# A change to a kernel

A Trainium2 kernel in Tile for eight cores. Each change is traced through the code before it is run; then its result is given, and at the end why.

## The inputs

From the reference program:

~~~python
kernel_name = 'mk_recurrent_d1_jaxref_r8_b58ba0'
_drawn_inputs = setup_float32
def setup_float32(seed: int=0):
    np.random.seed(seed)
    _w = jnp.asarray
    def _L0_attn_setup():
        import jax, jax.numpy as jnp
        import numpy as np
        EMBED_DIM = 256
        NUM_HEADS = 32
        HEAD_DIM = EMBED_DIM // NUM_HEADS
        BATCH = 2
        SEQ_LEN = 256
        key = jax.random.key(0)
        ks = jax.random.split(key, 5)
        scale = 1.0 / np.sqrt(EMBED_DIM)
        x = jax.random.normal(ks[0], (BATCH, SEQ_LEN, EMBED_DIM), dtype=jnp.float32)
        Wq = jax.random.normal(ks[1], (EMBED_DIM, EMBED_DIM), dtype=jnp.float32) * scale
        Wk = jax.random.normal(ks[2], (EMBED_DIM, EMBED_DIM), dtype=jnp.float32) * scale
        Wv = jax.random.normal(ks[3], (EMBED_DIM, EMBED_DIM), dtype=jnp.float32) * scale
        Wo = jax.random.normal(ks[4], (EMBED_DIM, EMBED_DIM), dtype=jnp.float32) * scale
        return {'x': x, 'Wq': Wq, 'Wk': Wk, 'Wv': Wv, 'Wo': Wo}
    _L0_attn_in = _L0_attn_setup()
    def _L0_ffn_setup():
        import jax, jax.numpy as jnp
        import numpy as np
        N_GROUP = 8
        TOPK_GROUP = 3
        TOP_K = 6
        ROUTED_SCALE = 1.0
        key = jax.random.key(0)
        ks = jax.random.split(key, 8)
        B, S, H, I, E = (2, 256, 256, 128, 32)
        SI = 2 * I
        s = 0.02
        return {'hidden_states': jax.random.normal(ks[0], (B, S, H), jnp.float32), 'gate_weight': jax.random.normal(ks[1], (E, H), jnp.float32) * s, 'w1': jax.random.normal(ks[2], (E, I, H), jnp.float32) * s, 'w2': jax.random.normal(ks[3], (E, H, I), jnp.float32) * s, 'w3': jax.random.normal(ks[4], (E, I, H), jnp.float32) * s, 'sw1': jax.random.normal(ks[5], (SI, H), jnp.float32) * s, 'sw2': jax.random.normal(ks[6], (H, SI), jnp.float32) * s, 'sw3': jax.random.normal(ks[7], (SI, H), jnp.float32) * s}
    _L0_ffn_in = _L0_ffn_setup()
    _d = {'L0_attn_x': _L0_attn_in['x'], 'L0_attn_Wq': _L0_attn_in['Wq'], 'L0_attn_Wk': _L0_attn_in['Wk'], 'L0_attn_Wv': _L0_attn_in['Wv'], 'L0_attn_Wo': _L0_attn_in['Wo'], 'L0_ffn_gate_weight': _L0_ffn_in['gate_weight'], 'L0_ffn_w1': _L0_ffn_in['w1'], 'L0_ffn_w2': _L0_ffn_in['w2'], 'L0_ffn_w3': _L0_ffn_in['w3'], 'L0_ffn_sw1': _L0_ffn_in['sw1'], 'L0_ffn_sw2': _L0_ffn_in['sw2'], 'L0_ffn_sw3': _L0_ffn_in['sw3']}
    _x0 = _d['L0_attn_x']
    _d['L0_attn_x'] = jax.random.normal(jax.random.fold_in(jax.random.key(0), 1), (8, 512, 256), dtype=_x0.dtype)
    del _x0
    return _d
def setup_float32(seed=0):
    import zlib
    import numpy as np
    out = dict(_drawn_inputs(seed))
    spreads = {}
    factors = {'L0_attn_Wq': 7.196,
     'L0_attn_Wk': 7.267,
     'L0_attn_Wv': 7.167,
     'L0_attn_Wo': 7.189,
     'L0_ffn_gate_weight': 8.0,
     'L0_ffn_w1': 8.0,
     'L0_ffn_w2': 8.0,
     'L0_ffn_w3': 8.0,
     'L0_ffn_sw1': 7.606,
     'L0_ffn_sw2': 7.551,
     'L0_ffn_sw3': 7.53}
    for name, (base, spread) in spreads.items():
        noise = np.random.default_rng([zlib.crc32(name.encode()), seed]).standard_normal(out[name].shape)
        drawn = base * np.exp(spread * noise) if base else spread * noise
        out[name] = jnp.asarray(drawn.astype(out[name].dtype))
    for name, factor in factors.items():
        out[name] = (out[name] * factor).astype(out[name].dtype)
    return out
def setup_inputs():
    return {k: jnp.asarray(v).astype(jnp.bfloat16) for k, v in setup_float32(0).items()}
~~~

## The kernel

This version passes the check below. Lines that stand in the diff are not repeated here, as marked.

~~~python
import numpy as np
# ... lines 2 to 8 stand in the diff
ALU = mybir.AluOpType
ACT = mybir.ActivationFunctionType
X = mybir.AxisListType.X
GROUPS = [list(range(8))]
ALL = ("core_a", "core_b", "hbm")
# ... lines 14 to 22 stand in the diff
        "L0_attn_Wv": (ALL, None),
# ... lines 24 to 29 stand in the diff
        _body(tc, nc, ins, outs[0])
def _body(tc, nc, ins, out):
    from contextlib import ExitStack
    x_d = ins["L0_attn_x"]
    act = nc.scalar.activation
    ISC = float(1.0 / np.sqrt(8.0))
    V, P_, T = nc.vector, nc.gpsimd, nc.tensor
    with ExitStack() as st:
        sb = st.enter_context(tc.sbuf_pool(name="sb", bufs=1))
        wk = st.enter_context(tc.sbuf_pool(name="wk", bufs=3))
        dr = st.enter_context(tc.tile_pool(name="dr", bufs=1, space=bass.MemoryType.DRAM))
        ps_m = st.enter_context(tc.psum_pool(name="ps_m", bufs=2))
        ps_h = st.enter_context(tc.psum_pool(name="ps_h", bufs=2))
        ps_y = st.enter_context(tc.psum_pool(name="ps_y", bufs=2))
        def S(name, shape, dt=BF):
            return sb.tile(shape, dt, name=name)
        gw = S("gw", [32, 256])
        xb = S("xb", [128, 4, 256])
        w1n = S("w1n", [128, 4, 256])
        w3n = S("w3n", [128, 4, 256])
        w2n = S("w2n", [128, 4, 2, 128])
        wq, wkk, wo = [S(n, [128, 2, 256]) for n in ("wq", "wkk", "wo")]
        sw1, sw3, sw2, wv = [S(n, [32, 256]) for n in ("sw1", "sw3", "sw2", "wv")]
        ones = S("ones", [128, 128])
        ident = S("ident", [128, 128])
        identr = S("identr", [128, 128], F32R)
        zer = S("zer", [128, 256])
        scr = S("scr", [128, 1], F32)
        epst = S("epst", [128, 1], F32)
        wsend = S("wsend", [128, 4, 768])
        wa0 = S("wa0", [128, 8, 512])
        wb0 = S("wb0", [128, 8, 256])
        wall = [None] + [S(f"wall{c}", [128, 8, 768]) for c in range(1, 4)]
# ... lines 63 to 79 stand in the diff
            for e in range(a, b):
                ld(out=w2n[:, e], in_=w2v[:, e])
        def ldk(t, key):
            ld(out=t[:], in_=ins[key].rearrange("(k p) f -> p k f", p=128))
        ldw(ld, 0, 1)
        ldk(wkk, "L0_attn_Wk")
        ldk(wq, "L0_attn_Wq")
        ldw(ld, 1, 2)
# ... lines 88 to 100 stand in the diff
        wps = ps_m.tile([128, 256], F32, name="wps", tag="m")
        def warm(n, wps):
            for _ in range(n):
                T.matmul(wps[:], zer[:, 0:128], zer[:], start=True, stop=True)
        warm(10, wps)
        rr = [0]
        def hp(shape, dt, name):
            rr[0] += 1
            k = rr[0] % 3
            if k == 0:
                return ps_m.tile(shape, dt, name=name, tag="m")
            return ps_h.tile(shape, dt, name=name, tag=("h1", "h3")[k - 1])
        def cp(eng, o, i):
            if eng is nc.scalar:
                eng.copy(out=o, in_=i)
            else:
                eng.tensor_copy(out=o, in_=i)
        def transposes(blocks, dst, eng, name, alloc=None):
            n = len(blocks)
            w = blocks[0].shape[0]
            p = (alloc or hp)([128, n, w], BF, name)
            for q, b in enumerate(blocks):
                T.transpose(p[:, q, :], b, ident[:w, :w])
            cp(eng, dst, p[:])
        def mp(shape, dt, name):
            return ps_m.tile(shape, dt, name=name, tag="m")
        def yp(shape, dt, name):
            return ps_y.tile(shape, dt, name=name, tag="y")
        gT = S("gT", [128, 2, 32])
        xrT = S("xrT", [128, 2, 512])
        for k in range(2):
            transposes([xb[:, j, k * 128 : (k + 1) * 128] for j in range(4)],
                       xrT[:, k, :].rearrange("p (j t) -> p j t", j=4), nc.scalar, f"xrp{k}")
            if k == 0:
                transposes([gw[:, q * 128 : (q + 1) * 128] for q in range(2)], gT[:], nc.scalar, "gTp")
        st6 = S("st6", [128, 4, 6], F32)
        mv = S("mv", [128, 4, 2], F32)
        for j in range(4):
            V.bn_stats(out=st6[:, j, :], in_=xb[:, j, :])
        for j in range(4):
            V.bn_aggr(out=mv[:, j, :], in_=st6[:, j, :])
        rstd = S("rstd", [128, 4], F32)
        std = S("std", [128, 4], F32)
        act(out=std[:], in_=mv[:, :, 1], func=ACT.Sqrt, bias=epst[:])
        def wblocks(c):
# ... lines 146 to 159 stand in the diff
            if c == 5:
                P_.tensor_copy(out=shT[:].rearrange("p q (r i) -> p q r i", r=8),
                               in_=sall[:].rearrange("p r q i -> p q r i"))
        xc = S("xc", [128, 3, 256], F32)
        P_.tensor_tensor(out=xc[:], in0=xb[:, 1:4, :], in1=mv[:, 1:4, 0:1].to_broadcast([128, 3, 256]),
                         op=ALU.subtract)
        b0 = wblocks(0)
        transposes(b0[:4], wsend[:, 0, 0:512].rearrange("p (q i) -> p q i", q=4), nc.vector, "wp0a")
        transposes(b0[4:], wsend[:, 0, 512:768].rearrange("p (q i) -> p q i", q=2), nc.scalar, "wp0b")
        act(out=scr[:], in_=scr[:], func=ACT.Exp)
        wsendout(0)
        wsendout(4)
        lg_ps = hp([128, 5, 32], F32, "lg_ps")
        for k in range(2):
            T.matmul(lg_ps[:, 4, :], ones[:], gT[:, k, :], start=(k == 0), stop=(k == 1))
        for j in range(4):
            for k in range(2):
                T.matmul(lg_ps[:, j, :], xrT[:, k, j * 128 : (j + 1) * 128], gT[:, k, :],
                         start=(k == 0), stop=(k == 1))
        w1_ps = yp([128, 6, 128], BF, "w1_ps")
        for q, b in enumerate(wblocks(1)):
            T.transpose(w1_ps[:, q, :], b, ident[:])
        s_ps = mp([128, 8, 32], BF, "ssp")
        for q in range(8):
# ... lines 184 to 190 stand in the diff
        mg = S("mg", [128, 4, 32], F32)
# ... lines 192 to 239 stand in the diff
        den = S("den", [128, 4], F32)
# ... lines 241 to 278 stand in the diff
            for eb in range(2):
                for k in range(2):
                    T.matmul(M_ps[:, eb, :], G[:, k, eb * 128 : (eb + 1) * 128], wk32[:, k, :],
                             start=(k == 0), stop=(k == 1))
            cp(nc.scalar, M[:], M_ps[:])
        def e_S():
            S_ps = yp([128, 2, 256], F32, "S_ps")
            for eb in range(2):
                for k in range(2):
                    T.matmul(S_ps[:, eb, :], wq32[:, k, eb * 128 : (eb + 1) * 128], M[:, k, :],
                             start=(k == 0), stop=(k == 1))
            V.tensor_reduce(out=smax[:], in_=S_ps[:], axis=X, op=ALU.max)
            V.tensor_scalar(out=smax[:], in0=smax[:], scalar1=-ISC, scalar2=None, op0=ALU.mult)
            att["S"] = S_ps
        def e_exp():
            S_ps = att["S"]
# ... lines 295 to 385 stand in the diff
        def e_wos():
            V.reciprocal(out=zrow[:], in_=zrow[:])
            for eb in range(2):
                V.tensor_scalar(out=wos[:, eb, :], in0=wo[:, eb, :], scalar1=zrow[:, eb : eb + 1],
                                scalar2=None, op0=ALU.mult)
        def e_P():
            P_ps = mp([128, 2, 256], F32, "P_ps")
            for fb in range(2):
                for k in range(2):
                    T.matmul(P_ps[:, fb, :], A[:, k, fb * 128 : (fb + 1) * 128], wos[:, k, :],
                             start=(k == 0), stop=(k == 1))
            cp(nc.scalar, P[:], P_ps[:])
        def e_R():
            R_ps = mp([128, 2, 256], F32, "R_ps")
            for eb in range(2):
                for k in range(2):
                    T.matmul(R_ps[:, eb, :], shT[:, 6 + k, eb * 128 : (eb + 1) * 128], P[:, k, :], start=(k == 0), stop=(k == 1))
            cp(nc.scalar, Rt[:], R_ps[:])
        def e_s(jp):
            s_ps = mp([128, 2, 256], F32, "s_ps")
            for jj in range(2):
                for k in range(2):
                    j = jp * 2 + jj
# ... lines 409 to 454 stand in the diff
~~~

## The check

Each version is built for the chip and then run in the instruction-level simulator with its race detector on. The run must end, and the outputs must be finite and agree with the reference within bounds. A version can fail by a data race, a semaphore race, a deadlock, NaN or inf, wrong values, a read of memory that it has not written, or a refusal by the build. The simulator fills memory that was never written with NaN and refuses most reads of bytes that still belong to an earlier tile. Tile gives a tile its slot at its first write; tiles of one tag take their slots in the order in which the code first writes them, while other ready work may be reordered; a deadlock over slots is found when the kernel is built.

## Change 1, to the kernel above

~~~diff
--- before.py
+++ after.py
@@ -2,7 +2,7 @@
 import concourse.bass as bass
 import concourse.tile as tile
 from concourse import mybir
-from concourse.masks import make_identity
+from concourse.masks import make_identity, make_upper_triangular
 BF = mybir.dt.bfloat16
 F32 = mybir.dt.float32
 F32R = mybir.dt.float32r
@@ -14,9 +14,6 @@
 def input_shard_spec():
     return {
         "L0_attn_x": (ALL, None, None),
-        "L0_ffn_w1": (ALL, None, None),
-        "L0_ffn_w2": (ALL, None, None),
-        "L0_ffn_w3": (ALL, None, None),
         "L0_ffn_sw1": (ALL, None),
         "L0_ffn_sw2": (ALL, None),
         "L0_ffn_sw3": (ALL, None),
@@ -24,6 +21,8 @@
     }
 ENG = mybir.EngineType
 NTANH = 3
+NDIRECT = 4
+CAP = 128
 def kernel(tc: tile.TileContext, ins: dict, outs: list) -> None:
     nc = tc.nc
     with tc.manual_schedule(engines={ENG.PE, ENG.Activation, ENG.DVE, ENG.Pool, ENG.SP}):
@@ -63,17 +62,17 @@
         ssend = S("ssend", [128, 8, 32])
         sall = S("sall", [128, 8, 8, 32])
         shT = S("shT", [128, 8, 256])
-        cebc = S("cebc", [128, 32, 512])
         s_sb = S("s_sb", [128, 4, 256])
-        pieces = [(0, 2), (2, 1), (3, 1)]
+        pieces = [(0, 2), (2, 2)]
         osb = [S(f"osb{i}", [128, n, 256]) for i, (j0, n) in enumerate(pieces)]
         oall = [S(f"oall{i}", [128, 8, n, 256]) for i, (j0, n) in enumerate(pieces)]
+        pid = nc.sync.partition_id()
         ld = nc.sync.dma_start
         nc.scalar.dma_start(out=gw[:], in_=ins["L0_ffn_gate_weight"][:, :])
         ld(out=xb[:], in_=x_d[0, :, :].rearrange("(p j) e -> p j e", j=4))
-        w1v = ins["L0_ffn_w1"].rearrange("e i h -> i e h")
-        w3v = ins["L0_ffn_w3"].rearrange("e i h -> i e h")
-        w2v = ins["L0_ffn_w2"].rearrange("e (k p) i -> p e k i", p=128)
+        w1v = ins["L0_ffn_w1"].rearrange("(c r) i h -> i r c h", r=8)[:, bass.ds(pid, 1)].rearrange("i r c h -> i (r c) h")
+        w3v = ins["L0_ffn_w3"].rearrange("(c r) i h -> i r c h", r=8)[:, bass.ds(pid, 1)].rearrange("i r c h -> i (r c) h")
+        w2v = ins["L0_ffn_w2"].rearrange("(c r) (k p) i -> p r c k i", r=8, p=128)[:, bass.ds(pid, 1)].rearrange("p r c k i -> p (r c) k i")
         def ldw(ld, a, b):
             ld(out=w1n[:, a:b], in_=w1v[:, a:b])
             ld(out=w3n[:, a:b], in_=w3v[:, a:b])
@@ -88,13 +87,17 @@
         ldw(ld, 2, 4)
         ldk(wo, "L0_attn_Wo")
         cc = st.enter_context(tc.collective(
-            replica_groups=GROUPS, shared_outs=[w[:] for w in [wa0, wb0, sall] + wall[1:] + oall], sems=10))
+            replica_groups=GROUPS, shared_outs=[w[:] for w in [wa0, wb0, sall] + wall[1:] + oall], sems=16))
         V.memset(zer[:], 0.0)
         V.memset(scr[:], 1.0)
         V.memset(ones[:], 1.0)
         V.memset(epst[:], 1e-5)
         act(out=scr[:], in_=scr[:], func=ACT.Sqrt)
         make_identity(nc, ident[:])
+        tri = S("tri", [128, 128])
+        make_upper_triangular(nc, tri[:], diag=False)
+        iota = S("iota", [128, 2, 128])
+        P_.iota(iota[:], pattern=[[1, 256]], base=0, channel_multiplier=0, allow_small_or_imprecise_dtypes=True)
         P_.tensor_copy(out=identr[:], in_=ident[:])
         for t, key in ((sw1, "L0_ffn_sw1"), (sw3, "L0_ffn_sw3"), (sw2, "L0_ffn_sw2"), (wv, "L0_attn_Wv")):
             nc.gpsimd.dma_start(out=t[:], in_=ins[key][:, :])
@@ -146,14 +149,17 @@
             b = [w1n[:, c, k * 128 : (k + 1) * 128] for k in range(2)]
             b += [w3n[:, c, k * 128 : (k + 1) * 128] for k in range(2)]
             return b + [w2n[:, c, k, :] for k in range(2)]
-        def weights(c, eng, alloc=None):
-            transposes(wblocks(c), wsend[:, c, :].rearrange("p (q i) -> p q i", q=6), eng, f"wp{c}", alloc)
+        def weights(c, eng, alloc=None, q0=0):
+            transposes(wblocks(c)[q0:], wsend[:, c, q0 * 128 :].rearrange("p (q i) -> p q i", i=128), eng, f"wp{c}", alloc)
         winc = [None] * 6
         def wsendout(c):
             dst, src = {0: (wa0, wsend[:, 0, 0:512]), 4: (wb0, wsend[:, 0, 512:768]),
                         5: (sall, ssend[:].rearrange("p q i -> p (q i)"))}.get(c) or (wall[c], wsend[:, c, :])
             d = dst[:].rearrange("p r q i -> p r (q i)") if c == 5 else dst[:]
             winc[c] = cc.remote_dma_broadcast_einops(d, src, remote_sem=cc.sems[c], repeat="R p f -> S p R f")
+        def wsendpart(a, b):
+            return cc.remote_dma_broadcast_einops(wall[1][:, :, a:b], wsend[:, 1, a:b], remote_sem=cc.sems[1],
+                                                  repeat="R p f -> S p R f")
         def wwait(c):
             dst = {0: wa0, 4: wb0, 5: sall}.get(c) or wall[c]
             cc.wait_inc(cc.sems[c], winc[c], acquire=[dst[:]])
@@ -184,7 +190,7 @@
             src = (sw1, sw3, sw2, wv)[q // 2]
             T.transpose(s_ps[:, q, :], src[:, (q % 2) * 128 : (q % 2 + 1) * 128], ident[:32, :32])
         wps2 = yp([128, 256], F32, "wps2")
-        warm(18, wps2)
+        warm(4, wps2)
         V.reciprocal(out=rstd[:], in_=std[:])
         nmr = S("nmr", [128, 4], F32)
         V.scalar_tensor_tensor(out=nmr[:], in0=mv[:, :, 0], scalar=-1.0, in1=rstd[:], op0=ALU.mult, op1=ALU.mult)
@@ -192,48 +198,68 @@
         V.tensor_tensor(out=mg[:], in0=lg_ps[:, 4:5, :].to_broadcast([128, 4, 32]),
                         in1=mv[:, :, 0:1].to_broadcast([128, 4, 32]), op=ALU.mult)
         xnr = S("xnr", [128, 4, 256], F32R)
+        xnb = S("xnb", [128, 4, 256])
         xnT = S("xnT", [128, 2, 512])
         P_.tensor_tensor(out=xnr[:, 1:4, :], in0=xc[:], in1=rstd[:, 1:4].unsqueeze(2).to_broadcast([128, 3, 256]),
                          op=ALU.mult)
         wq32 = S("wq32", [128, 2, 256], F32R)
         wk32 = S("wk32", [128, 2, 256], F32R)
-        P_.tensor_copy(out=wk32[:], in_=wkk[:])
-        P_.tensor_copy(out=wq32[:], in_=wq[:])
+        def e_xnb(j):
+            V.tensor_scalar(out=xnb[:, j, :], in0=xb[:, j, :], scalar1=rstd[:, j : j + 1],
+                            scalar2=nmr[:, j : j + 1], op0=ALU.mult, op1=ALU.add)
         L = S("L", [128, 4, 32], F32)
         V.tensor_tensor(out=L[:], in0=lg_ps[:, 0:4, :], in1=mg[:], op=ALU.subtract)
+        e_xnb(0)
         gm = S("gm", [128, 4, 8], F32)
         V.tensor_reduce(out=gm[:].rearrange("p j g -> p (j g)"),
                         in_=L[:].rearrange("p j (g q) -> p (j g) q", q=4), axis=X, op=ALU.max)
+        e_xnb(1)
         g8 = S("g8", [128, 4, 8], F32)
         for j in range(4):
             V.max(out=g8[:, j, :], in_=gm[:, j, :])
         ex = S("ex", [128, 4, 32], F32)
+        msk = S("msk", [128, 4, 8])
+        V.tensor_tensor(out=msk[:], in0=gm[:], in1=g8[:, :, 2:3].to_broadcast([128, 4, 8]), op=ALU.is_ge)
         nb = S("nb", [128, 4], F32)
         V.scalar_tensor_tensor(out=nb[:], in0=g8[:, :, 0], scalar=-1.0, in1=rstd[:], op0=ALU.mult, op1=ALU.mult)
         zz = S("zz", [128, 4], F32)
-        def xnr_act(j):
-            act(out=xnr[:, j, :], in_=xb[:, j, :], func=ACT.Identity, bias=nmr[:, j : j + 1], scale=rstd[:, j : j + 1])
-        xnr_act(0)
+        rank_ps = mp([128, 4, 8], F32, "rank_ps")
+        T.matmul(rank_ps[:].rearrange("p j g -> p (j g)"), tri[:], msk[:].rearrange("p j g -> p (j g)"),
+                 start=True, stop=False, skip_group_check=True)
+        for j in (1, 3):
+            T.matmul(rank_ps[:, j, :], ones[:], msk[:, j - 1, :], start=False, stop=True, skip_group_check=True)
+        act(out=xnr[:, 0, :], in_=xb[:, 0, :], func=ACT.Identity, bias=nmr[:, 0:1], scale=rstd[:, 0:1])
         for j in range(4):
             act(out=ex[:, j, :], in_=L[:, j, :], func=ACT.Exp, bias=nb[:, j : j + 1], scale=rstd[:, j : j + 1],
                 accum_out=zz[:, j : j + 1])
         ind = S("ind", [128, 4, 8], F32)
         V.tensor_tensor(out=ind[:], in0=gm[:], in1=g8[:, :, 2:3].to_broadcast([128, 4, 8]), op=ALU.is_lt)
+        e_xnb(2)
         ml = S("ml", [128, 4, 32], F32)
         V.scalar_tensor_tensor(
             out=ml[:].rearrange("p j (g q) -> p (j g) q", q=4),
             in0=ind[:].rearrange("p j g -> p (j g)").unsqueeze(2).to_broadcast([128, 32, 4]),
             scalar=-1e30, in1=L[:].rearrange("p j (g q) -> p (j g) q", q=4), op0=ALU.mult, op1=ALU.add)
+        e_xnb(3)
+        pos = S("pos", [128, 4, 8], F32)
+        V.scalar_tensor_tensor(out=pos[:], in0=ind[:], scalar=1000.0, in1=rank_ps[:], op0=ALU.mult, op1=ALU.add)
         m8 = S("m8", [128, 4, 8], F32)
         for j in range(4):
             V.max(out=m8[:, j, :], in_=ml[:, j, :])
+        Gt = S("Gt", [128, 4, 8, 128])
+        def onehot(eng, out, j, g, ch=0):
+            eng.tensor_scalar(out=out, in0=iota[:, ch, :], scalar1=pos[:, j, g : g + 1], scalar2=None, op0=ALU.is_equal)
+        def onehots(g):
+            for j in range(4):
+                onehot(P_, Gt[:, j, g, :], j, g)
+        for g in range(2):
+            for j in range(2):
+                onehot(V, Gt[:, j, g, :], j, g)
         sel = S("sel", [128, 4, 32], F32)
         V.tensor_tensor(out=sel[:], in0=ml[:], in1=m8[:, :, 5:6].to_broadcast([128, 4, 32]), op=ALU.is_ge)
-        for k in range(2):
-            xp = hp([128, 4, 128], F32R, f"xnp{k}")
-            for j in range(4):
-                T.transpose(xp[:, j, :], xnr[:, j, k * 128 : (k + 1) * 128], identr[:])
-            cp((nc.vector, nc.scalar)[k], xnT[:, k, :].rearrange("p (j t) -> p j t", j=4), xp[:])
+        for g in range(2):
+            for j in range(2, 4):
+                onehot(V, Gt[:, j, g, :], j, g)
         V.tensor_tensor(out=sel[:], in0=sel[:], in1=ex[:], op=ALU.mult)
         ss = S("ss", [128, 4], F32)
         V.tensor_reduce(out=ss[:], in_=sel[:], axis=X, op=ALU.add)
@@ -241,38 +267,70 @@
         V.scalar_tensor_tensor(out=den[:], in0=zz[:], scalar=1e-20, in1=ss[:], op0=ALU.mult, op1=ALU.add)
         V.reciprocal(out=den[:], in_=den[:])
         comb = S("comb", [128, 4, 32])
-        V.tensor_tensor(out=comb[:].rearrange("p j (c r) -> p j r c", r=8),
-                        in0=sel[:].rearrange("p j (r c) -> p j r c", c=4),
-                        in1=den[:].unsqueeze(2).unsqueeze(3).to_broadcast([128, 4, 8, 4]), op=ALU.mult)
+        V.tensor_tensor(out=comb[:], in0=sel[:], in1=den[:].unsqueeze(2).to_broadcast([128, 4, 32]), op=ALU.mult)
+        onehots(2)
+        P_.tensor_copy(out=wk32[:], in_=wkk[:])
+        onehots(3)
+        P_.tensor_copy(out=wq32[:], in_=wq[:])
         cp(nc.vector, wsend[:, 1, :].rearrange("p (q i) -> p q i", q=6), w1_ps[:])
         wsendout(1)
+        for g in range(4, 8):
+            onehots(g)
         G = S("G", [128, 2, 256], F32R)
+        xg = S("xg", [128, 16, 2, 128])
+        Sg = S("Sg", [128, 8, 512])
+        csl = S("csl", [128, 64])
+        cT = S("cT", [64, 128])
+        ce_d = dr.tile([64, 128], BF, name="ce_d")
+        cebc = S("cebc", [128, 64, 128])
+        def gather(ps, half, onehot_of):
+            for k in range(2):
+                for jj in range(2):
+                    T.matmul(ps[:, k, :], xnb[:, half * 2 + jj, k * 128 : (k + 1) * 128], onehot_of(jj),
+                             start=(jj == 0), stop=(jj == 1))
+        def prep_x(half, gs, eng=None, alloc=None):
+            n = len(gs)
+            ps = (alloc or mp)([128, n, 2, 128], F32, "xg_ps")
+            for i, g in enumerate(gs):
+                gather(ps[:, i], half, lambda jj: Gt[:, half * 2 + jj, g, :])
+            cp(eng or nc.scalar, xg[:, half * 8 + gs[0] : half * 8 + gs[0] + n], ps[:])
+        def prep_S(g, eng=None):
+            ps = mp([128, 4, 128], BF, "S_ps")
+            for j in range(4):
+                T.transpose(ps[:, j, :], Gt[:, j, g, :], ident[:])
+            cp(eng or nc.scalar, Sg[:, g, :].rearrange("p (j t) -> p j t", j=4), ps[:])
+        def e_ce():
+            ps = mp([128, 2, 8, 4], F32, "csl_ps")
+            for half in range(2):
+                for g in range(8):
+                    for jj in range(2):
+                        j = half * 2 + jj
+                        T.matmul(ps[:, half, g, :], Gt[:, j, g, :], comb[:, j, 4 * g : 4 * g + 4],
+                                 start=(jj == 0), stop=(jj == 1))
+            V.tensor_copy(out=csl[:], in_=ps[:].rearrange("p a g q -> p (a g q)"))
+            cT_ps = mp([64, 128], BF, "cT_ps")
+            T.transpose(cT_ps[:], csl[:], ident[:])
+            V.tensor_copy(out=cT[:], in_=cT_ps[:])
+            ld(out=ce_d[:], in_=cT[:])
+            for lo, hi in ((8, 16), (16, 32), (40, 64)):
+                ld(out=cebc[:, lo:hi, :], in_=ce_d[lo:hi, :].partition_broadcast(128))
+        prep_x(0, [0, 1], alloc=hp)
+        xnT_ps = hp([128, 2, 4, 128], BF, "xnT_ps")
+        for k in range(2):
+            for j in range(4):
+                T.transpose(xnT_ps[:, k, j, :], xnb[:, j, k * 128 : (k + 1) * 128], ident[:])
         cp(nc.scalar, ssend[:], s_ps[:])
         G_ps = yp([128, 2, 256], F32, "G_ps")
         for eb in range(2):
             for j in range(4):
                 T.matmul(G_ps[:, eb, :], xnr[:, j, eb * 128 : (eb + 1) * 128], xnr[:, j, :],
                          start=(j == 0), stop=(j == 3))
+        cp(nc.scalar, G[:], G_ps[:])
+        cp(nc.scalar, xnT[:].rearrange("p k (j t) -> p k j t", j=4), xnT_ps[:])
         M = S("M", [128, 2, 256], F32R)
         A = S("A", [128, 2, 256])
         smax = S("smax", [128, 2], F32)
         zrow = S("zrow", [128, 2], F32)
-        cT = S("cT", [32, 4, 128])
-        ce_d = dr.tile([32, 512], BF, name="ce_d")
-        def e_ce():
-            cT_ps = mp([32, 4, 128], BF, "cT_ps")
-            for j in range(4):
-                T.transpose(cT_ps[:, j, :], comb[:, j, :], ident[:])
-            V.tensor_copy(out=cT[:], in_=cT_ps[:])
-            ld(out=ce_d[:], in_=cT[:].rearrange("e j t -> e (j t)"))
-            for lo, hi in ((8, 12), (12, 20)):
-                ld(out=cebc[:, lo:hi, 0:256], in_=ce_d[lo:hi, 0:256].partition_broadcast(128))
-        def e_ce0b():
-            nc.gpsimd.dma_start(out=cebc[:, 20:32, 0:256], in_=ce_d[20:32, 0:256].partition_broadcast(128))
-        def e_ce1():
-            for lo in (0, 16):
-                nc.gpsimd.dma_start(out=cebc[:, lo : lo + 16, 256:512],
-                                    in_=ce_d[lo : lo + 16, 256:512].partition_broadcast(128))
         att = {}
         def e_M():
             M_ps = yp([128, 2, 256], F32, "M_ps")
@@ -295,91 +353,172 @@
             for eb in range(2):
                 act(out=A[:, eb, :], in_=S_ps[:, eb, :], func=ACT.Exp, bias=smax[:, eb : eb + 1], scale=ISC,
                     accum_out=zrow[:, eb : eb + 1])
-        def ce_pe(step):
-            n = 2 * step
-            cps = mp([128, 2, 256], F32, "cps")
-            for q in range(2):
-                for j in range(2):
-                    T.matmul(cps[:, q, j * 128 : (j + 1) * 128],
-                             comb[:, j, n + q : n + q + 1].to_broadcast([128, 128]), ident[:], start=True, stop=True)
-            act(out=cebc[:, n : n + 2, 0:256], in_=cps[:], func=ACT.Copy, scale=0.5 if step < NTANH else 1.0)
         SH = -1
-        def units(piece, step):
-            if step == SH:
+        def units(g):
+            if g == SH:
                 return [([shT[:, k, q * 128 : (q + 1) * 128] for k in range(2)],
                          [shT[:, 2 + k, q * 128 : (q + 1) * 128] for k in range(2)],
-                         shT[:, 4 + q, :]) for q in range(2)], None
-            per = 2 if pieces[piece][1] == 2 else 4
-            n0 = step * per
+                         shT[:, 4 + q, :]) for q in range(2)]
+            c, kk = divmod(g, 2)
+            u, w2, o = (wa0, wb0, 0) if c == 0 else (wall[c], wall[c], 512)
             r = []
-            for n in range(n0, n0 + per):
-                w = wall[n // 8][:, n % 8, :] if n >= 8 else wa0[:, n, :]
-                r.append(([w[:, k * 128 : (k + 1) * 128] for k in range(2)],
-                          [w[:, 256 + k * 128 : 256 + (k + 1) * 128] for k in range(2)],
-                          w[:, 512:768] if n >= 8 else wb0[:, n, :]))
-            return r, n0
-        def front(piece, step):
-            j0, nt = pieces[piece]
-            t0, nk = j0 * 128, nt * 128
-            us, n0 = units(piece, step)
+            for q in range(4):
+                e = kk * 4 + q
+                r.append(([u[:, e, k * 128 : (k + 1) * 128] for k in range(2)],
+                          [u[:, e, 256 + k * 128 : 256 + (k + 1) * 128] for k in range(2)],
+                          w2[:, e, o : o + 256]))
+            return r
+        def weigh(ps, g, half, onehot_of):
+            for q in range(4):
+                for jj in range(2):
+                    j = half * 2 + jj
+                    T.matmul(ps[:, q, :], comb[:, j, 4 * g + q : 4 * g + q + 1].to_broadcast([128, 128]),
+                             onehot_of(jj), start=(jj == 0), stop=(jj == 1))
+        def hidden(g, rhs, nk, cbc_of, tanh=False, mid=()):
+            us = units(g)
             nu = len(us)
             h1 = ps_h.tile([128, nu, nk], F32, name="h1", tag="h1")
             h3 = ps_h.tile([128, nu, nk], F32, name="h3", tag="h3")
             for q, (a, b, _) in enumerate(us):
                 for k in range(2):
-                    T.matmul(h1[:, q, :], a[k], xnT[:, k, t0 : t0 + nk], start=(k == 0), stop=(k == 1))
+                    T.matmul(h1[:, q, :], a[k], rhs[k], start=(k == 0), stop=(k == 1))
             for q, (a, b, _) in enumerate(us):
                 for k in range(2):
-                    T.matmul(h3[:, q, :], b[k], xnT[:, k, t0 : t0 + nk], start=(k == 0), stop=(k == 1))
-            g = wk.tile([128, nu, nk], BF, name="g", tag="g")
+                    T.matmul(h3[:, q, :], b[k], rhs[k], start=(k == 0), stop=(k == 1))
+            gt = wk.tile([128, nu, nk], BF, name="g", tag="g")
             h = wk.tile([128, nu, nk], BF, name="h", tag="h")
-            tanh = piece == 0 and 0 <= step < NTANH
             if tanh:
                 th = wk.tile([128, nu, nk], F32, name="th", tag="th")
                 act(out=th[:], in_=h1[:], func=ACT.Tanh, scale=0.5)
+                V.scalar_tensor_tensor(out=gt[:], in0=th[:], scalar=1.0, in1=h1[:], op0=ALU.add, op1=ALU.mult)
             else:
-                act(out=g[:], in_=h1[:], func=ACT.Silu)
-            for f in mid.get((piece, step), []):
+                act(out=gt[:], in_=h1[:], func=ACT.Silu)
+            cbc = cbc_of()
+            for f in mid:
                 f()
-            if n0 is None:
-                V.tensor_tensor(out=h[:], in0=h3[:], in1=g[:], op=ALU.mult)
-            else:
-                u = wk.tile([128, nu, nk], BF, name="u", tag="u")
-                V.tensor_tensor(out=u[:], in0=h3[:], in1=cebc[:, n0 : n0 + nu, t0 : t0 + nk], op=ALU.mult)
-                if tanh:
-                    V.scalar_tensor_tensor(out=g[:], in0=th[:], scalar=1.0, in1=h1[:], op0=ALU.add, op1=ALU.mult)
-                V.tensor_tensor(out=h[:], in0=u[:], in1=g[:], op=ALU.mult)
+            if cbc is None:
+                V.tensor_tensor(out=h[:], in0=h3[:], in1=gt[:], op=ALU.mult)
+                return h
+            u = wk.tile([128, nu, nk], BF, name="u", tag="u")
+            V.tensor_tensor(out=u[:], in0=h3[:], in1=cbc, op=ALU.mult)
+            V.tensor_tensor(out=h[:], in0=u[:], in1=gt[:], op=ALU.mult)
             return h
-        ys = [None] * 3
-        A0 = list(range(16))
-        orders = [A0[:13] + [SH] + A0[13:], [0, 1, 2, SH, 3, 4, 5, 6, 7], [0, 1, 2, 3, 4, 5, 6, 7, SH]]
-        oinc = [None] * 3
-        def back(piece, step, h):
-            us, _ = units(piece, step)
-            nt = pieces[piece][1]
-            first, lst = step == orders[piece][0], step == orders[piece][-1]
+        ys = [None, None]
+        steps = ([(0, 0), (1, 0), (0, 1), (1, 1)] + [(g, 0) for g in range(2, 8)] + [(SH, 0)]
+                 + [(g, 1) for g in range(2, 8)] + [(SH, 1)])
+        def front(i):
+            g, half = steps[i]
+            if g == SH:
+                return hidden(g, [xnT[:, k, half * 256 : half * 256 + 256] for k in range(2)], 256, lambda: None)
+            def cbc_of():
+                if i < NDIRECT:
+                    ps = mp([128, 4, 128], F32, "cb_ps")
+                    weigh(ps, g, half, lambda jj: Gt[:, half * 2 + jj, g, :])
+                    cb = wk.tile([128, 4, 128], BF, name="cb", tag="cb")
+                    act(out=cb[:], in_=ps[:], func=ACT.Copy, scale=0.5 if i < NTANH else 1.0)
+                    return cb[:]
+                r0 = (half * 8 + g) * 4
+                return cebc[:, r0 : r0 + 4, :]
+            return hidden(g, [xg[:, half * 8 + g, k, :] for k in range(2)], 128, cbc_of, tanh=i < NTANH,
+                          mid=mids.get(i, []))
+        def reduce(g, h):
+            yg_ps = mp([128, 256], F32, "yg_ps")
+            us = units(g)
+            for q in range(4):
+                T.matmul(yg_ps[:], h[:, q, :], us[q][2], start=(q == 0), stop=(q == 3))
+            yg = wk.tile([128, 256], BF, name="yg", tag="yg")
+            cp(nc.scalar, yg[:], yg_ps[:])
+            return yg
+        def scatter(half, yg, slots):
+            first = ys[half] is None
             if first:
-                ys[piece] = ps_y.tile([128, nt, 256], F32, name="y", tag="y")
-            for q in range(len(us)):
-                for jj in range(nt):
-                    T.matmul(ys[piece][:, jj, :], h[:, q, jj * 128 : (jj + 1) * 128], us[q][2],
-                             start=(first and q == 0 and jj == 0),
-                             stop=(lst and q == len(us) - 1), skip_group_check=True)
-        parts = [[(0, 128)], [(0, 128)], [(0, 64), (64, 128)]]
-        osem = [6, 7, 8]
-        def finish(piece):
-            j0, nt = pieces[piece]
+                ys[half] = yp([128, 2, 256], F32, "y")
+            for jj in range(2):
+                T.matmul(ys[half][:, jj, :], slots(jj), yg, start=(first and jj == 0), stop=False,
+                         skip_group_check=True)
+        def back(i, h):
+            g, half = steps[i]
+            if g != SH:
+                pend_s.append((i, reduce(g, h)))
+                return
+            us = units(g)
+            for q in range(2):
+                for jj in range(2):
+                    T.matmul(ys[half][:, jj, :], h[:, q, jj * 128 : (jj + 1) * 128], us[q][2], start=False, stop=False,
+                             skip_group_check=True)
+        def pop_s():
+            i, yg = pend_s.pop(0)
+            g, half = steps[i]
+            scatter(half, yg[:], lambda jj: Sg[:, g, (half * 2 + jj) * 128 : (half * 2 + jj + 1) * 128])
+        I32 = mybir.dt.int32
+        ov = S("ov", [128, 4, 8], F32)
+        ovm = S("ovm", [128, 1], F32)
+        ovb = S("ovb", [128, 1])
+        flag = S("flag", [1, 1], I32)
+        def e_flag():
+            V.scalar_tensor_tensor(out=ov[:], in0=ind[:], scalar=-2000.0, in1=pos[:], op0=ALU.mult, op1=ALU.add)
+            V.tensor_reduce(out=ovm[:], in_=ov[:].rearrange("p j g -> p (j g)"), axis=X, op=ALU.max)
+            V.tensor_scalar(out=ovb[:], in0=ovm[:], scalar1=CAP - 0.5, scalar2=None, op0=ALU.is_ge)
+            ps = mp([1, 1], F32, "flag_ps")
+            T.matmul(ps[:], ovb[:], ones[:, 0:1], start=True, stop=True)
+            V.tensor_copy(out=flag[:], in_=ps[:])
+        def e_load():
+            att["flag"] = nc.values_load(flag[0:1, 0:1], engines=[ENG.PE, ENG.Activation, ENG.DVE, ENG.Pool],
+                                         min_val=0, max_val=128)
+        def e_rest():
+            h1 = ps_h.tile([128, 4, 128], F32, name="h1", tag="h1")
+            h3 = ps_h.tile([128, 4, 128], F32, name="h3", tag="h3")
+            pm = mp([128, 4, 128], F32, "rest_ps")
+            G1, x1, s1 = [S(n, [128, 2, 128]) for n in ("G1", "x1", "s1")]
+            gt, u, h, cb = [S(n, [128, 4, 128]) for n in ("gt1", "u1", "hh1", "cb1")]
+            yg = S("yg1", [128, 2, 128])
+            for t in (G1, x1, s1, gt, u, h, cb, yg):
+                P_.memset(t[:], 0.0)
+            V.tensor_copy(out=h1[:, 0, 0:1], in_=zer[:, 0:1])
+            V.tensor_copy(out=h3[:, 0, 0:1], in_=zer[:, 0:1])
+            V.tensor_copy(out=pm[:, 0, 0:1], in_=zer[:, 0:1])
+            with tc.If(att["flag"] > 0):
+                for half in range(2):
+                    for g in range(8):
+                        us = units(g)
+                        for jj in range(2):
+                            onehot(V, G1[:, jj, :], half * 2 + jj, g, 1)
+                        gather(pm[:, 0:2, :], half, lambda jj: G1[:, jj, :])
+                        for jj in range(2):
+                            T.matmul(pm[:, 2 + jj, :], G1[:, jj, :], ident[:], start=True, stop=True)
+                        cp(nc.scalar, x1[:], pm[:, 0:2, :])
+                        cp(nc.scalar, s1[:], pm[:, 2:4, :])
+                        weigh(pm, g, half, lambda jj: G1[:, jj, :])
+                        cp(nc.scalar, cb[:], pm[:])
+                        for q, (a, b, _) in enumerate(us):
+                            for k in range(2):
+                                T.matmul(h1[:, q, :], a[k], x1[:, k, :], start=(k == 0), stop=(k == 1))
+                                T.matmul(h3[:, q, :], b[k], x1[:, k, :], start=(k == 0), stop=(k == 1))
+                        act(out=gt[:], in_=h1[:], func=ACT.Silu)
+                        V.tensor_tensor(out=u[:], in0=h3[:], in1=cb[:], op=ALU.mult)
+                        V.tensor_tensor(out=h[:], in0=u[:], in1=gt[:], op=ALU.mult)
+                        for q in range(4):
+                            T.matmul(pm[:, 0:2, :].rearrange("p a f -> p (a f)"), h[:, q, :], us[q][2],
+                                     start=(q == 0), stop=(q == 3))
+                        cp(nc.scalar, yg[:], pm[:, 0:2, :])
+                        scatter(half, yg[:].rearrange("p a f -> p (a f)"), lambda jj: s1[:, jj, :])
+        parts = [[(slice(0, 128), slice(0, 2))],
+                 [(slice(32 * q, 32 * q + 32), jj) for jj in range(2) for q in range(4)]]
+        osem = [6, 7]
+        oinc = [None, None]
+        def finish(half):
+            j0, nt = pieces[half]
             gl = wk.tile([128, nt, 256], BF, name="gl", tag="gl")
-            act(out=gl[:], in_=ys[piece][:], func=ACT.Silu)
+            act(out=gl[:], in_=ys[half][:], func=ACT.Silu)
             z = wk.tile([128, nt, 256], BF, name="z", tag="z")
-            eng = V if piece == 2 else P_
+            eng = V if half else P_
             eng.tensor_tensor(out=z[:], in0=gl[:], in1=s_sb[:, j0 : j0 + nt, :], op=ALU.mult)
-            eng.tensor_tensor(out=osb[piece][:], in0=z[:], in1=xb[:, j0 : j0 + nt, :], op=ALU.add)
-            oinc[piece] = []
-            for i, (a, b) in enumerate(parts[piece]):
-                oinc[piece].append(cc.remote_dma_broadcast_einops(
-                    oall[piece][a:b], osb[piece][a:b], remote_sem=cc.sems[osem[piece] + i],
-                    repeat="R p a f -> S p R a f"))
+            eng.tensor_tensor(out=osb[half][:], in0=z[:], in1=xb[:, j0 : j0 + nt, :], op=ALU.add)
+            oinc[half] = []
+            for i, (p, jj) in enumerate(parts[half]):
+                pat = "R p f -> S p R f" if isinstance(jj, int) else "R p a f -> S p R a f"
+                oinc[half].append(cc.remote_dma_broadcast_einops(
+                    oall[half][p, :, jj], osb[half][p, jj], remote_sem=cc.sems[osem[half] + i], repeat=pat))
         wos = S("wos", [128, 2, 256])
         P = S("P", [128, 2, 256])
         Rt = S("Rt", [128, 2, 256])
@@ -409,46 +548,53 @@
                     T.matmul(s_ps[:, jj, :], xnT[:, k, j * 128 : (j + 1) * 128], Rt[:, k, :],
                              start=(k == 0), stop=(k == 1))
             cp(nc.scalar, s_sb[:, jp * 2 : jp * 2 + 2, :], s_ps[:])
-        cp(nc.scalar, G[:], G_ps[:])
+        def send(c):
+            weights(c, nc.scalar, mp)
+            wsendout(c)
         wwait(0)
         wwait(4)
-        mid = {(0, 0): [lambda: ce_pe(0), e_ce], (0, 1): [lambda: wsendout(5)]}
+        mids = {1: [e_S]}
         hooks = {
-            0: [e_M, lambda: ce_pe(1)],
-            1: [e_S, lambda: ce_pe(2)],
-            2: [e_exp, lambda: ce_pe(3), lambda: wwait(1)],
-            3: [lambda: weights(2, nc.scalar, mp), lambda: wsendout(2), e_ce0b, e_wos],
-            5: [e_P],
-            6: [lambda: weights(3, nc.scalar, mp), lambda: wsendout(3)],
-            7: [e_ce1, lambda: wwait(2)],
-            8: [lambda: wwait(5), lambda: wwait(3)],
-            13: [e_R],
-            14: [lambda: e_s(0)],
-            15: [lambda: e_s(1)],
+            0: [e_M, lambda: prep_x(1, [0, 1]), lambda: prep_S(0)],
+            1: [e_ce, lambda: prep_S(1)],
+            2: [e_exp, lambda: prep_x(0, [2, 3])],
+            3: [lambda: send(2), e_wos, lambda: prep_S(2), lambda: wwait(1)],
+            4: [lambda: prep_S(3), lambda: prep_x(0, [4, 5])],
+            5: [e_P, lambda: send(3), lambda: wsendout(5), lambda: prep_S(4), lambda: wwait(2)],
+            6: [lambda: prep_S(5), lambda: prep_x(0, [6, 7])],
+            7: [lambda: prep_S(6), e_flag, lambda: wwait(3)],
+            8: [lambda: prep_S(7)],
+            9: [lambda: wwait(5), lambda: prep_x(1, [2, 3]), e_load],
+            10: [e_R],
+            11: [lambda: e_s(0), lambda: prep_x(1, [4, 5])],
+            12: [lambda: e_s(1)],
+            13: [lambda: prep_x(1, [6, 7])],
         }
-        pend, done = [], []
-        def pop():
-            piece, step, h = pend.pop(0)
-            back(piece, step, h)
-            if step == orders[piece][-1]:
-                done.append(piece)
-        for piece in range(3):
-            for step in orders[piece]:
-                h = front(piece, step)
-                if done:
-                    finish(done.pop())
-                pend.append((piece, step, h))
-                keep = 2 if (piece, step) == (2, 6) or (piece < 2 and step == SH) else 1
-                while len(pend) > keep:
-                    pop()
-                if piece == 0:
-                    for f in hooks.get(step, []):
-                        f()
-        while pend:
-            pop()
-        finish(done.pop())
-        ov = out.rearrange("r (p j) e -> p r j e", j=4)
-        for i, (j0, nt) in enumerate(pieces):
-            for q, (a, b) in enumerate(parts[i]):
-                cc.wait_inc(cc.sems[osem[i] + q], oinc[i][q], acquire=[oall[i][a:b]])
-                ld(out=ov[a:b, :, j0 : j0 + nt, :], in_=oall[i][a:b])
+        pend_b, pend_s = [], []
+        for i in range(len(steps)):
+            h = front(i)
+            if i == 13:
+                finish(0)
+            for f in hooks.get(i, []):
+                f()
+            if pend_s:
+                pop_s()
+            if pend_b:
+                back(*pend_b.pop(0))
+            pend_b.append((i, h))
+            if i == 12:
+                e_rest()
+        while pend_s or pend_b:
+            if pend_b:
+                back(*pend_b.pop(0))
+            while pend_s:
+                pop_s()
+        finish(1)
+        ov_ = out.rearrange("r (p j) e -> p r j e", j=4)
+        n = 0
+        for half, (j0, nt) in enumerate(pieces):
+            for i, (p, jj) in enumerate(parts[half]):
+                cc.wait_inc(cc.sems[osem[half] + i], oinc[half][i], acquire=[oall[half][p, :, jj]])
+                js = j0 + jj if isinstance(jj, int) else slice(j0, j0 + nt)
+                (nc.scalar if n % 2 else nc.sync).dma_start(out=ov_[p, :, js], in_=oall[half][p, :, jj])
+                n += 1
~~~

### Trace

1. Hunks in order.
 - Import of `make_upper_triangular`; w1, w2 and w3 leave the shard spec; `NDIRECT`, `CAP` added.
 - `cebc` is reborn as [128,64,128]; `pieces` becomes two halves; w views are sliced by `pid`.
 - `sems=16`; `tri`, `iota` added; `weights` gets `q0`; `wsendpart` added, never called.
 - `warm(4)`; `xnb`, `msk`, `rank_ps` (tag m), `pos`, `Gt`; `comb` no longer permuted.
 - `xg`, `Sg`, `csl`, new `e_ce`, `prep_x`, `prep_S`, `xnT_ps`.
 - New `units(g)`, `hidden`, `reduce`/`scatter`, `e_flag`/`e_load`/`e_rest` with a runtime `tc.If`.
 - Output sems 6 and 7 to 14; new hooks and loop.

2. Do the weights land on the expert that is consumed? w1 is [32,128,256]; `"(c r) i h -> i r c h", r=8` at r=pid gives a core experts 8c+pid for c=0..3. After the broadcast, slot r of `wall[c]` is expert 8c+r. `units(g)` takes c=g//2 and e=(g%2)*4+q, so 8c+e=4g+q. For g=5, q=1: c=2, e=5, expert 21=4*5+1. `comb[:, j, 4*g+q]` is in natural order now, because the permuting rearrange was removed in the same edit. All loads through these views are on `nc.sync`, the engine that owns `pid`.

3. Ranks. `tri` without diagonal, as lhsT, counts earlier selected partitions for all 32 columns, with start=True. Then j=1 and j=3 add `ones` times `msk` of j-1, start=False, on columns whose bits the first matmul set, so they accumulate. The PSUM page of the Trainium skill says a stop flag has no observable effect on hardware, so on the chip columns 0 and 2 without stop are readable. Each half has ranks 0..255. `pos` adds 1000 to unselected groups, which no iota value meets. Iota values to 255 are exact in bf16.

4. Gather and scatter. `gather` multiplies `xnb` [tokens, features] by the one-hot [tokens, slots], giving [features, slots], summed over two jj. Two groups fill 2*2*128 fp32, exactly one bank; each (i,k) group ends before the next starts. `prep_S` transposes to [slots, tokens]. `scatter` with lhsT [slots, tokens] and `yg` [slots,256] gives tokens by features. Only the first jj starts; jj=1 finds cleared bits and overwrites. That is the idiom the PSUM page allows for disjoint columns.

5. Does every step have its inputs? Step order is (0,0),(1,0),(0,1),(1,1), g=2..7 of half 0, SH, g=2..7 of half 1, SH.
 - xg: groups 0,1 of half 0 before the loop, of half 1 in hook 0 (read at step 2); 2,3 in hook 2 (read at 4); 4,5 in hook 4 (read at 6); 6,7 in hook 6 (read at 8); half 1 in hooks 9, 11, 13 (read at 11, 13, 15).
 - Sg: g=0 in hook 0, popped at i=2; g=1 in hook 1, popped at 3; g=2 in hook 3, popped at i=6; g=7 in hook 8, popped at i=11.
 - Weights: g=2 at step 4 after `wwait(1)` in hook 3; g=4 at 6 after `wwait(2)` in hook 5; g=6 at 8 after `wwait(3)` in hook 7.
 - shT: `wwait(5)` in hook 9, read at 10.
 
6. `cebc` rows 0..7 and 32..39 are never loaded: are they read? Rows are (half*8+g)*4. Steps 0..3 go through `weigh`, which covers g=0,1 of both halves, precisely those rows. Step 4 reads row 8, step 11 row 40; both are in (8,16) and (40,64). The 0.5 factor goes with `i < NTANH`, the same test as `tanh`.

7. Slot cycles. Tag m in code order: wps, xrp1, lg_ps, ssp, rank_ps, then `cb_ps`. rank_ps may need lg_ps, whose readers `mg` and `L` come earlier; `cb_ps` may need ssp, which `cp(nc.scalar, ssend[:], s_ps[:])` reads earlier. hp call 7 gives h1 for the xg tile and call 8 gives h3 for xnT_ps; both are copied before `front(0)`. Tag y: w1_ps, wps2, G_ps, M_ps, S_ps, ys0, ys1. S_ps is last read by `e_exp` in hook 2; ys0 is first written in the pop after that, ys1 at i=4. In each case the release precedes the demand in code order, so in-order queues see no cycle.

8. Do the outputs close before use? Step 9 is reduced at i=10 and scattered at i=11; SH of half 0 is folded at i=11; `e_rest` runs at the end of i=12; `finish(0)` is at i=13. s_sb for j 0,1 is written in hook 11 and for 2,3 in hook 12. For half 1 the tail loop does back(17), then pops 16, then `finish(1)`. A fault could hide in an unpopped entry, but both lists drain.

9. The overflow branch. `ov` gives the rank for selected and about -1000+rank otherwise; `is_ge` 127.5 marks rank 128 upward; the matmul with `ones` counts at most 128 partitions, matching `max_val=128`. h1, h3 and pm get a first write outside the `If`, so they own slots on either path, and scratch tiles are memset. Inside, gather, `s1`, weigh and `h` each overwrite whole regions before the reads. Both ys exist by i=12. Tile's lowering of `If` under manual scheduling, with SP not among the loading engines, is not visible. About 96 of 256 tokens per group are expected, so the branch is probably not taken.

10. Semaphores. Inputs use 0..5, half 0 uses 6, half 1 uses 7+i for i=0..7, so 14 at most, below 16. Each of 6 to 14 is waited with its own `oinc` and acquires only its own region. The parts are 4 partition ranges by 2 jj, covering the tile. Stores on `nc.scalar` read the acquired region, a dependency Tile tracks.

11. Operand rules and space. Pool's one-hots and its copies to `wk32` and `wq32` read `iota`, `pos`, `wkk` and `wq`, all SBUF; `rank_ps` is read by V with one PSUM input. The new matmuls' operands are bf16 pairs; transposes keep bf16. Space is about 204,000 bytes per partition against about 208 KiB, including 26,112 for wk and 6,144 for `e_rest`; the margin exceeds 5 KiB. The `iota` pattern of one dimension against a [128,2,128] output agrees in count (256); the Trainium skill does not say more.

12. Weighing. No fault was found. The riskiest new access is the runtime `If` with its PSUM tiles, supported by the writes to `h1[:, 0, 0:1]`, `h3` and `pm` outside it; next is the partly loaded `cebc`, closed by `if i < NDIRECT`. A builder objection to the branch or the dynamic slice would be the likely alternative. The forecast is a pass.

Verdict before the run: it passes the check (chance of passing: 77 in 100).

### Result

The version passed the check.

## Why change 1 passed

A near version deadlocked:

~~~text
concourse.bass_interp.DeadlockException: Deadlock detected!
Tile h_1147 (needed by I-1112, BassTileConditionalBlock from kernel.py::469) is waiting for a slot of tag 'h' (without tag= or offset=, a tile's tag is its name) of pool 'wk' (bufs=3); only 1 of that tag's slots is held (by h_1094), but this control-flow block can't start until as many are free as its body uses.
If the tiles on a line above must be live at the same time, raise bufs= for their tag or give some of them another tag.
Core 0, ins I-2059, InstMatmult from kernel.py::388 deadlocked waiting for instruction I-1112, BassTileConditionalBlock from kernel.py::469 to start in instruction I-2059
[cut]
~~~

From that version to this one (the hunks that bear on the fault; 3 others are left out):

~~~diff
--- before.py
+++ after.py
@@ -369,6 +369,5 @@
                           w2[:, e, o : o + 256]))
             return r
-        def weigh(g, half, onehot_of, scale):
-            ps = mp([128, 4, 128], F32, "cb_ps")
+        def weigh(ps, g, half, onehot_of):
             for q in range(4):
                 for jj in range(2):
@@ -376,7 +375,4 @@
                     T.matmul(ps[:, q, :], comb[:, j, 4 * g + q : 4 * g + q + 1].to_broadcast([128, 128]),
                              onehot_of(jj), start=(jj == 0), stop=(jj == 1))
-            cb = wk.tile([128, 4, 128], BF, name="cb", tag="cb")
-            act(out=cb[:], in_=ps[:], func=ACT.Copy, scale=scale)
-            return cb[:]
         def hidden(g, rhs, nk, cbc_of, tanh=False, mid=()):
             us = units(g)
@@ -467,22 +467,40 @@
                                          min_val=0, max_val=128)
         def e_rest():
+            h1 = ps_h.tile([128, 4, 128], F32, name="h1", tag="h1")
+            h3 = ps_h.tile([128, 4, 128], F32, name="h3", tag="h3")
+            pm = mp([128, 4, 128], F32, "rest_ps")
+            G1, x1, s1 = [S(n, [128, 2, 128]) for n in ("G1", "x1", "s1")]
+            gt, u, h, cb = [S(n, [128, 4, 128]) for n in ("gt1", "u1", "hh1", "cb1")]
+            yg = S("yg1", [128, 2, 128])
+            for t in (G1, x1, s1, gt, u, h, cb, yg):
+                P_.memset(t[:], 0.0)
+            V.tensor_copy(out=h1[:, 0, 0:1], in_=zer[:, 0:1])
+            V.tensor_copy(out=h3[:, 0, 0:1], in_=zer[:, 0:1])
+            V.tensor_copy(out=pm[:, 0, 0:1], in_=zer[:, 0:1])
             with tc.If(att["flag"] > 0):
                 for half in range(2):
                     for g in range(8):
-                        G1 = wk.tile([128, 2, 128], BF, name="G1", tag="G1")
+                        us = units(g)
                         for jj in range(2):
                             onehot(V, G1[:, jj, :], half * 2 + jj, g, 1)
-                        ps = mp([128, 2, 128], F32, "xg1_ps")
-                        gather(ps, half, lambda jj: G1[:, jj, :])
-                        x1 = wk.tile([128, 2, 128], BF, name="x1", tag="x1")
-                        cp(nc.scalar, x1[:], ps[:])
-                        s1_ps = mp([128, 2, 128], BF, "s1_ps")
+                        gather(pm[:, 0:2, :], half, lambda jj: G1[:, jj, :])
                         for jj in range(2):
-                            T.transpose(s1_ps[:, jj, :], G1[:, jj, :], ident[:])
-                        s1 = wk.tile([128, 2, 128], BF, name="s1", tag="s1")
-                        cp(nc.scalar, s1[:], s1_ps[:])
-                        h = hidden(g, [x1[:, k, :] for k in range(2)], 128,
-                                   lambda: weigh(g, half, lambda jj: G1[:, jj, :], 1.0))
-                        scatter(half, reduce(g, h), lambda jj: s1[:, jj, :])
+                            T.matmul(pm[:, 2 + jj, :], G1[:, jj, :], ident[:], start=True, stop=True)
+                        cp(nc.scalar, x1[:], pm[:, 0:2, :])
+                        cp(nc.scalar, s1[:], pm[:, 2:4, :])
+                        weigh(pm, g, half, lambda jj: G1[:, jj, :])
+                        cp(nc.scalar, cb[:], pm[:])
+                        for q, (a, b, _) in enumerate(us):
+                            for k in range(2):
+                                T.matmul(h1[:, q, :], a[k], x1[:, k, :], start=(k == 0), stop=(k == 1))
+                                T.matmul(h3[:, q, :], b[k], x1[:, k, :], start=(k == 0), stop=(k == 1))
+                        act(out=gt[:], in_=h1[:], func=ACT.Silu)
+                        V.tensor_tensor(out=u[:], in0=h3[:], in1=cb[:], op=ALU.mult)
+                        V.tensor_tensor(out=h[:], in0=u[:], in1=gt[:], op=ALU.mult)
+                        for q in range(4):
+                            T.matmul(pm[:, 0:2, :].rearrange("p a f -> p (a f)"), h[:, q, :], us[q][2],
+                                     start=(q == 0), stop=(q == 3))
+                        cp(nc.scalar, yg[:], pm[:, 0:2, :])
+                        scatter(half, yg[:].rearrange("p a f -> p (a f)"), lambda jj: s1[:, jj, :])
         parts = [[(slice(0, 128), slice(0, 2))],
                  [(slice(32 * q, 32 * q + 32), jj) for jj in range(2) for q in range(4)]]
~~~

The weakest place is `with tc.If(att["flag"] > 0):` in `e_rest`. The rule comes from the message: a control-flow block cannot start until as many slots of a tag are free as its body uses, beyond those that the tiles it uses own already.

The near body called `hidden` for each half and group. That opened `wk` tiles of tag `h` (bufs=3) inside the block. One slot was held by `h_1094`, likely the step-12 tile: `pend_b.append((i, h))` precedes `e_rest()`, and its `back` comes only in the next trip. Two of the three slots were free and that was too few, so the body uses all three. The block waited for the held slot, while I-2059, an InstMatmult, waited for the block. By the numbering of the printed hunk, line 388 is the `h1` matmul in `hidden`, so I-2059 is not itself the reader of `h_1094`. In the loop that reader is the matmul in `reduce`, called by `back`, which follows the next trip's `front`. The printed message is cut, so this last link is inferred from the code.

The passing version opens nothing inside the block. `G1`, `x1`, `s1`, `gt`, `u`, `h`, `cb` and `yg` are `S(...)` tiles of the bufs=1 pool under their own names, for example `hh1`, and `P_.memset(t[:], 0.0)` writes them first. `h1`, `h3` and `pm` get a column from `V.tensor_copy` before the branch. `weigh` takes `ps` and no longer makes `cb`. The body therefore needs no `h` slot, and `pend_b` may keep its tile across the block.

On a chip. No chip run of this version is shown, and a pass in the simulator leaves that open.

The trace in hindsight. The forecast was right. Step 9 decided it: tiles written outside the `If` "own slots on either path", which is the needed property. It did not ask whether the `pend_b` tile of tag `h`, live across the block, could block its start, and neither step 9 nor step 12 credits the choice of `S(...)` names over `wk` tags for the scratch tiles. Recounted: 26,112 for `wk`, 6,144 for `e_rest`, about 203,900 in all, and semaphores up to 14. Step 9's lowering doubt is settled as far as the build accepting the block; the overflow arm's values are not run unless the flag is above 0. Step 11 left the `iota` shape open; the pass settles that the checker accepts it.

To carry over. When a runtime `If` is added inside a software-pipelined loop, list the tiles its body first writes and their tags, then check for each tag that the slots not held across the block by a later access, read or write, are at least as many as the body uses.
